# A change to a kernel

A Trainium2 kernel in raw Bass. Each change is traced through the code before it is run; then its result is given, and at the end why.

## The inputs

From the reference program:

~~~python
kernel_name = 'mk_cond_resid_d2_seqx_r8_7426c0'
~~~

The reference program's inputs, by name, type and shape:

~~~text
x: float32 [64, 32, 512]
itok_B_0_7: int32 [64]
itok_B_4_50: int32 [64]
L0_cond_W: float32 [512, 512]
L0_cond_Wr: float32 [8, 512]
L0_cond_A: float32 [8, 16, 512]
L0_cond_B: float32 [8, 512, 16]
L1_cond_A: float32 [64, 512, 16]
L1_cond_B: float32 [64, 16, 512]
~~~

## The kernel

This version passes the check below. Parts that the changes do not touch are left out, as marked.

~~~python
from contextlib import ExitStack
import concourse.bass as bass
from concourse import mybir
P = 128
F32 = mybir.dt.float32
F32R = mybir.dt.float32r
BF16 = mybir.dt.bfloat16
I32 = mybir.dt.int32
U32 = mybir.dt.uint32
ALU = mybir.AluOpType
ACT = mybir.ActivationFunctionType
LANG_BIAS = 5.0
SCALING0 = 32.0 / 16.0
WARM = 6
def two_block_kernel(nc, x, id_table, w, aw, b0, a1, b1, out, *, tokens_per_batch,
                     experts, rank, adapters):
    _, NB, K, TB = x.shape
    D = K * P
    AWN = aw.shape[2]
    H = experts * rank
    TILES = TB // P
    BPG = P // rank
    GT = BPG * tokens_per_batch
    GPB = TB // GT
    NG = NB * GPB
    CW = 32
    CT = P // CW
    BPT = CW // rank
    NT = BPT * tokens_per_batch
    assert H == P and GPB == 2 and K == 4 and TILES == 4 and TILES // 2 * AWN <= 512
    SLOTS = 2 * GPB
    with ExitStack() as ctx:
        def sb(name, shape, dt=F32):
            return ctx.enter_context(nc.sbuf_tensor(name, shape, dt))
        def psum(name):
            return ctx.enter_context(nc.psum_tensor(name, [P, 512], F32))
        def sem(name):
            return ctx.enter_context(nc.semaphore(name))
        xs = sb("xs", [P, NB, K, TB])
        x_hi, x_lo = sb("x_hi", [P, 2, K, TB], F32R), sb("x_lo", [P, 2, K, TB], F32R)
        ws = sb("ws", [P, K, K, P])
        w_hi, w_lo = sb("w_hi", [P, K, K, P], F32R), sb("w_lo", [P, K, K, P], F32R)
        aws = sb("aws", [P, K, AWN])
        b0s = sb("b0s", [P, D])
        b0_hi, b0_lo = sb("b0_hi", [P, D], F32R), sb("b0_lo", [P, D], F32R)
        rows = sb("rows", [P, SLOTS, D])
        b1s = sb("b1s", [P, NG, BPG * rank, K])
        a1_ops = sb("a1_ops", [P, SLOTS, 2, D], F32R)
        a1_hi, a1_rest = sb("a1_hi", [P, GPB, D], F32R), sb("a1_rest", [P, GPB, D])
        logits = sb("logits", [P, TILES, experts])
        top = sb("top", [P, TILES, 8])
        top_at = sb("top_at", [P, TILES, 8], U32)
# ... lines 53 to 58 left out
        picked_w = sb("picked_w", [P, TILES, 2, experts])
        gate = sb("gate", [P, TILES, experts])
        gated = sb("gated", [P, TILES, H])
        gt_hi, gt_lo = sb("gt_hi", [P, TB], F32R), sb("gt_lo", [P, TB], F32R)
        down = sb("down", [P, GPB, GT])
        down_ops = sb("down_ops", [P, SLOTS, 2, GT], F32R)
        zeros = sb("zeros", [P, 512], BF16)
# ... lines 66 to 68 left out
        own_in_half = sb("own_in_half", [P, BPG // 2])
        expert_no = sb("expert_no", [P, experts])
        part_no = sb("part_no", [P, 1], I32)
        rank_no = sb("rank_no", [P, 1], I32)
        IDS = NG + NG * BPG
        ids = sb("ids", [P, IDS + NB * TILES], I32)
        adapter_ids, language_ids = ids[:, 0:IDS], ids[:, IDS:]
        wrap = sb("wrap", [P, IDS], I32)
        wrapped = sb("wrapped", [P, IDS], I32)
        clamped = sb("clamped", [P, IDS], I32)
        row_base = sb("row_base", [P, NG], I32)
        row_at = sb("row_at", [P, NG], I32)
        is_language = sb("is_language", [P, NB, TILES, experts])
        main = [psum(f"main{i}") for i in range(4)]
        aw_ps = [psum(f"aw_ps{i}") for i in range(2)]
        side = [psum(f"side{i}") for i in range(2)]
        ids_loaded = sem("ids_loaded")
        x0_loaded = [sem(f"x0_loaded{c}") for c in range(K)]
        x_loaded = [None] + [sem(f"x_loaded{t}") for t in range(1, NB)]
        w_loaded = [sem(f"w_loaded{c}") for c in range(K)]
        aw_loaded = [sem("aw_loaded0"), sem("aw_loaded_rest")]
# ... lines 90 to 93 left out
        const_step, const_ready = sem("const_step"), sem("const_ready")
        x_lo_ready, a1_lo_ready, w_lo_ready = sem("x_lo_ready"), sem("a1_lo_ready"), sem("w_lo_ready")
        w_hi_ready, b0_hi_ready = sem("w_hi_ready"), sem("b0_hi_ready")
        x_hi_ready, a1_hi_ready, a1_packed = sem("x_hi_ready"), sem("a1_hi_ready"), sem("a1_packed")
        gt_hi_ready, down_hi_ready = sem("gt_hi_ready"), sem("down_hi_ready")
# ... lines 99 to 102 left out
        gt_lo_ready = sem("gt_lo_ready")
        down_ready, down_lo_ready = sem("down_ready"), sem("down_lo_ready")
        pads_ready = sem("pads_ready")
        gap_ready, gated_ready = sem("gap_ready"), sem("gated_ready")
        x2_ready, row_at_ready, clamped_ready = sem("x2_ready"), sem("row_at_ready"), sem("clamped_ready")
        vector_step, index_step = sem("vector_step"), sem("index_step")
        rank_ready = sem("rank_ready")
        aw_done, base_done, lora_done = sem("aw_done"), sem("base_done"), sem("lora_done")
        gt_done, down_done, up_done = sem("gt_done"), sem("down_done"), sem("up_done")
        PARTS = K * GPB
        up_banks = main[2:] + side[:1] + aw_ps + side[:1] + aw_ps
        EARLY = 5
        last_banks = main + side + aw_ps
        last_x1_banks = [main[K - 1], aw_ps[0]]
        halves = [slice(0, P // 2), slice(P // 2, P)]
        def packed(g):
            return g // GPB < NB - 1
        def h_parts(u):
            if u == 0:
                banks, n = [side[1], side[0]] + aw_ps, 1
            else:
                banks, n = aw_ps, TILES // 2
            return [(slice(i * n, (i + 1) * n), bank[:, 0:n * AWN].rearrange("p (j n) -> p j n", j=n))
                    for i, bank in enumerate(banks)]
        block = ctx.enter_context(nc.Block())
        @block.sync
        def _(sp):
            for c in range(K):
                sp.dma_start(xs[:, 0, c, :], x[:, 0, c, :]).then_inc(x0_loaded[c], 16)
            sp.dma_start(ws[:, 0], w[:, 0]).then_inc(w_loaded[0], 16)
            sp.wait_ge(x0_loaded[1], 16)
            sp.dma_start(ws[:, 1], w[:, 1]).then_inc(w_loaded[1], 16)
            sp.dma_start(ids[:], id_table).then_inc(ids_loaded, 16)
            sp.wait_ge(x0_loaded[2], 16)
            sp.dma_start(ws[:, 2], w[:, 2]).then_inc(w_loaded[2], 16)
            sp.dma_start(b0s[:], b0).then_inc(b0_loaded, 16)
            sp.wait_ge(x0_loaded[3], 16)
            sp.dma_start(ws[:, 3], w[:, 3]).then_inc(w_loaded[3], 16)
            sp.dma_start(xs[:, 1], x[:, 1]).then_inc(x_loaded[1], 16)
            def load_b1(g):
                _, ids = nc.values_load_multi_w_load_instructions(
                    clamped[0:1, NG + g * BPG:NG + (g + 1) * BPG], engines=[mybir.EngineType.SP], min_val=0,
                    max_val=adapters - 1, skip_runtime_bounds_check_because="GpSimd clamped them")
                for b, adapter in enumerate(ids):
                    sp.dma_start(b1s[:, g, b * rank:(b + 1) * rank],
                                 b1[bass.ds(adapter, 1)].rearrange("a p (r k) -> p (a r) k", k=K))\
                      .then_inc(b1_loaded[g], 16)
            sp.wait_ge(clamped_ready, 1)
            for t in range(NB):
                for g in range(t * GPB, (t + 1) * GPB):
                    load_b1(g)
                if t + 2 < NB:
                    sp.dma_start(xs[:, t + 2], x[:, t + 2]).then_inc(x_loaded[t + 2], 16)
            for t in range(NB - 1):
                for c in range(K):
                    sp.wait_ge(x2_ready, t * PARTS + (c + 1) * GPB)
                    sp.dma_start(out[:, t, c, :], xs[:, t, c, :]).then_inc(stored, 16)
            for s in range(GPB):
                n = slice(s * GT, (s + 1) * GT)
                for c in range(2, K + 1, 2):
                    sp.wait_ge(x2_ready, (NB - 1) * PARTS + s * K + c)
                    sp.dma_start(out[:, NB - 1, c - 2:c, n], xs[:, NB - 1, c - 2:c, n]).then_inc(stored, 16)
            sp.wait_ge(stored, 16 * (K * (NB - 1) + GPB * K // 2))
        @block.gpsimd
        def _(pool):
# ... lines 168 to 238 left out
        def _(act):
# ... lines 240 to 243 left out
            def round_hi(dst, src, ready):
                nc.scalar.activation(dst, src, ACT.Copy).then_inc(ready, 1)
# ... lines 246 to 248 left out
            def x_half(t, c):
                if t == 0:
                    act.wait_ge(x0_loaded[c], 16)
                elif c == 0:
                    act.wait_ge(x_loaded[t], 16)
                    if t >= 2:
                        act.wait_ge(base_done, (t - 1) * K)
                round_hi(x_hi[:, t % 2, c], xs[:, t, c], x_hi_ready)
            def a1_half(g):
                act.wait_ge(rows_loaded[g], 16)
                if g >= SLOTS:
                    act.wait_ge(up_done, PARTS * (g // GPB - 1))
                s = g % SLOTS
                if packed(g):
                    if g >= GPB:
                        act.wait_ge(a1_lo_ready, g - GPB + 1)
                    round_hi(a1_hi[:, g % GPB], rows[:, s], a1_hi_ready)
                else:
                    round_hi(a1_ops[:, s, 0], rows[:, s], a1_hi_ready)
            def pack_a1(g):
                act.wait_ge(a1_lo_ready, g + 1)
                s = g % SLOTS
                for h, own in enumerate(halves):
                    nc.scalar.activation(a1_ops[own, s, h], a1_hi[own, g % GPB], ACT.Copy)
                    last = nc.scalar.activation(a1_ops[halves[1 - h], s, h], a1_rest[own, g % GPB], ACT.Copy)
                last.then_inc(a1_packed, 1)
            def exp_gap(u):
                act.wait_ge(gap_ready, u + 1)
                nc.scalar.activation(gap_exp[:], gap[:], ACT.Exp).then_inc(exp_ready, 1)
            def gt_half(u):
                act.wait_ge(gt_done, u + 1)
                if u >= 1:
                    act.wait_ge(lora_done, u * K)
                round_hi(gt_hi[:], side[1][:], gt_hi_ready)
            def down_half(g):
                act.wait_ge(down_ready, g + 1)
                if g >= SLOTS:
                    act.wait_ge(up_done, PARTS * (g // GPB - 1))
                s = g % SLOTS
                if packed(g):
                    for to in (0, 1):
                        for h, own in enumerate(halves):
                            last = nc.scalar.activation(down_ops[halves[h ^ to], s, h, 0:GT // 2],
                                                        down[own, g % GPB, 0:GT // 2], ACT.Copy)
                        last.then_inc(down_hi_ready, 1)
                else:
                    round_hi(down_ops[:, s, 0], down[:, g % GPB], down_hi_ready)
# ... lines 296 to 299 left out
            exp_gap(0)
            act.wait_ge(b0_loaded, 16)
            round_hi(b0_hi[:], b0s[:], b0_hi_ready)
            for c in range(K):
                x_half(1, c)
            gt_half(0)
            for t in range(NB - 1):
                if t == 0:
                    for g in range(GPB):
                        a1_half(g)
                    for g in range(GPB):
                        pack_a1(g)
                exp_gap(t + 1)
                for g in range(t * GPB, (t + 1) * GPB):
                    down_half(g)
                gt_half(t + 1)
                for g in range((t + 1) * GPB, (t + 2) * GPB):
                    a1_half(g)
                if t + 2 < NB:
                    for c in range(K):
                        x_half(t + 2, c)
                    for g in range((t + 1) * GPB, (t + 2) * GPB):
# ... lines 322 to 325 left out
        def _(dve):
            steps = [0]
            def then_wait(instruction):
                steps[0] += 1
                instruction.then_inc(vector_step, 1)
                dve.wait_ge(vector_step, steps[0])
            def split_lo(dst, src, hi, ready):
                nc.vector.tensor_tensor(dst, src, hi.bitcast(F32), ALU.subtract).then_inc(ready, 1)
            def top_two(u):
                dve.wait_ge(aw_done, u + 1)
                for j, h in h_parts(u):
                    last = nc.vector.scalar_tensor_tensor(logits[:, j], is_language[:, u, j], LANG_BIAS,
                                                          h[:, :, H:AWN], ALU.mult, ALU.add)
                then_wait(last)
                for j in range(TILES):
                    last = nc.vector.max(top[:, j], logits[:, j])
                then_wait(last)
                nc.vector.tensor_tensor(gap[:], top[:, :, 1], top[:, :, 0], ALU.subtract).then_inc(gap_ready, 1)
            def pick():
                for j in range(TILES):
                    last = nc.vector.max_index(top_at[:, j], top[:, j], logits[:, j])
                then_wait(last)
                then_wait(nc.vector.tensor_tensor(
                    picked[:], top_at[:, :, 0:2].unsqueeze(3).broadcast_to([P, TILES, 2, experts]),
                    expert_no[:].unsqueeze(1).unsqueeze(1).broadcast_to([P, TILES, 2, experts]), ALU.is_equal))
            def gate_h(u):
                dve.wait_ge(exp_ready, u + 1)
                then_wait(nc.vector.tensor_scalar(denom[:], gap_exp[:], 1.0, None, ALU.add))
                then_wait(nc.vector.reciprocal(inv[:], denom[:]))
                nc.vector.tensor_scalar(weight[:, :, 0], inv[:], SCALING0, None, ALU.mult)
                then_wait(nc.vector.scalar_tensor_tensor(weight[:, :, 1], gap_exp[:], SCALING0, inv[:],
                                                         ALU.mult, ALU.mult))
                then_wait(nc.vector.tensor_tensor(
                    picked_w[:], picked[:], weight[:].unsqueeze(3).broadcast_to([P, TILES, 2, experts]), ALU.mult))
                then_wait(nc.vector.tensor_tensor(gate[:], picked_w[:, :, 0], picked_w[:, :, 1], ALU.add))
                if u >= 1:
                    dve.wait_ge(gt_done, u)
                for j, h in h_parts(u):
                    last = nc.vector.tensor_tensor(
                        gated[:, j].rearrange("p j (e r) -> p j e r", e=experts),
                        h[:, :, 0:H].rearrange("p j (e r) -> p j e r", e=experts),
                        gate[:, j].unsqueeze(3).broadcast_to([P, j.stop - j.start, experts, rank]), ALU.mult)
                    if j.stop in (TILES // 2, TILES):
                        last.then_inc(gated_ready, 1)
            def add_x1(t, c):
                dve.wait_ge(lora_done, t * K + c + 1)
                nc.vector.tensor_tensor(xs[:, t, c], main[c][:], xs[:, t, c], ALU.add).then_inc(x1_ready, 1)
            def add_x1_last(s):
                n = slice(s * GT, (s + 1) * GT)
                dve.wait_ge(lora_done, NB * K + s)
                nc.vector.tensor_tensor(xs[:, NB - 1, K - 1, n], last_x1_banks[s][:, 0:GT], xs[:, NB - 1, K - 1, n],
                                        ALU.add).then_inc(x1_ready, 1)
            def mask_down(g):
                dve.wait_ge(down_done, g + 1)
                tiles, own = (CT // 2, own_in_half) if packed(g) else (CT, own_batch)
                spread = [P, tiles, BPT, tokens_per_batch]
                nc.vector.tensor_tensor(
                    down[:, g % GPB, 0:tiles * NT].rearrange("p (j b n) -> p j b n", j=tiles, b=BPT),
                    side[g % 2][:, 0:NT].rearrange("p (b n) -> p b n", b=BPT).unsqueeze(1).broadcast_to(spread),
                    own[:].rearrange("p (j b) -> p j b", j=tiles).unsqueeze(3).broadcast_to(spread),
                    ALU.mult).then_inc(down_ready, 1)
            def down_rest(g):
                s = g % SLOTS
                if packed(g):
                    dve.wait_ge(down_hi_ready, 2 * g + 1)
                    for h, own in enumerate(halves):
                        last = nc.vector.tensor_tensor(
                            down_ops[own, s, h, GT // 2:], down[own, g % GPB, 0:GT // 2],
                            down_ops[own, s, h, 0:GT // 2].bitcast(F32), ALU.subtract)
                    last.then_inc(down_lo_ready, 1)
                else:
                    dve.wait_ge(down_hi_ready, NG - GPB + g + 1)
                    split_lo(down_ops[:, s, 1], down[:, g % GPB], down_ops[:, s, 0], down_lo_ready)
            def gt_rest(u):
                dve.wait_ge(gt_hi_ready, u + 1)
                split_lo(gt_lo[:], side[1][:], gt_hi[:], gt_lo_ready)
            def add_x2_last(s, c):
                n = slice(s * GT, (s + 1) * GT)
                dve.wait_ge(up_done, (NB - 1) * PARTS + s * K + c + 1)
                nc.vector.tensor_tensor(xs[:, NB - 1, c, n], last_banks[s * K + c][:, 0:GT], xs[:, NB - 1, c, n],
                                        ALU.add).then_inc(x2_ready, 1)
            def add_x2(t, parts):
                def one(i, part):
                    c, s = divmod(i, GPB)
                    to = xs[:, t, c, s * GT:(s + 1) * GT].rearrange("p (h n) -> p h n", h=2)
                    return nc.vector.tensor_tensor(
                        to, up_banks[i][:].rearrange("p (h q n) -> p h q n", h=2, q=2)[:, :, part], to, ALU.add)
                for i in parts:
                    dve.wait_ge(up_done, t * PARTS + i + 1)
                    last = one(i, 0)
                then_wait(last)
                for i in parts:
                    one(i, 1).then_inc(x2_ready, 1)
            def w_rest(c):
                dve.wait_ge(w_hi_ready, c)
                split_lo(w_lo[:, c], ws[:, c], w_hi[:, c], w_lo_ready)
            nc.vector.memset(zeros[:], 0.0).then_inc(zeros_ready, 1)
            for h in range(2):
                nc.vector.memset(down_ops[halves[1 - h], :, h, GT // 2:].bitcast(F32), 0.0).then_inc(pads_ready, 1)
            dve.wait_ge(const_ready, 1)
            nc.vector.tensor_scalar(rank_no[:], part_no[:], rank - 1, None, ALU.bitwise_and).then_inc(rank_ready, 1)
            dve.wait_ge(const_ready, 4)
            nc.vector.tensor_tensor(own_in_half[:], own_batch[:, 0:BPG // 2], own_batch[:, BPG // 2:],
                                    ALU.add).then_inc(vector_step, 1)
            steps[0] += 1
            def x0_rest(c):
                dve.wait_ge(x_hi_ready, c + 1)
                split_lo(x_lo[:, 0, c], xs[:, 0, c], x_hi[:, 0, c], x0_lo_ready)
            x0_rest(0)
            x0_rest(1)
            dve.wait_ge(w_loaded[0], 16)
            nc.vector.tensor_copy(w_hi[:, 0], ws[:, 0]).then_inc(w0_hi_ready, 1)
            dve.wait_ge(w0_hi_ready, 1)
            split_lo(w_lo[:, 0], ws[:, 0], w_hi[:, 0], w0_lo_ready)
            x0_rest(2)
            x0_rest(3)
            dve.wait_ge(ids_loaded, 16)
            then_wait(nc.vector.tensor_tensor(
                is_language[:].rearrange("p t j e -> p (t j) e"),
                language_ids.unsqueeze(2).broadcast_to([P, NB * TILES, experts]),
                expert_no[:].unsqueeze(1).broadcast_to([P, NB * TILES, experts]), ALU.is_equal))
            w_rest(1)
            top_two(0)
            pick()
            w_rest(2)
            w_rest(3)
            gate_h(0)
            dve.wait_ge(b0_hi_ready, 1)
            split_lo(b0_lo[:], b0s[:], b0_hi[:], b0_lo_ready)
            gt_rest(0)
            for t in range(NB):
                more = t + 1 < NB
                for c in range(K):
                    if c == 2 and t >= 1:
                        add_x2(t - 1, range(EARLY, PARTS))
                    if c == (K - 1 if t else 1) and more:
                        top_two(t + 1)
                    if more or c < K - 1:
                        add_x1(t, c)
                if more:
                    pick()
                    for g in range(t * GPB, (t + 1) * GPB):
                        mask_down(g)
                    gate_h(t + 1)
                    for g in range(t * GPB, (t + 1) * GPB):
                        down_rest(g)
                    gt_rest(t + 1)
                    for i in range(0, EARLY, 2):
                        add_x2(t, range(i, min(i + 2, EARLY)))
            add_x1_last(0)
            mask_down(NG - 2)
# ... lines 477 to 484 left out
        def _(pe):
            def base(t, c):
                if c == 0:
                    pe.wait_ge(w0_hi_ready, 1)
                else:
                    pe.wait_ge(w_hi_ready, c)
                if t >= 1:
                    if c < 2:
                        pe.wait_ge(x1_ready, (t - 1) * K + c + 1)
                    else:
                        pe.wait_ge(x2_ready, (t - 1) * PARTS + c - 1)
                base_products(t, c, main[c][:], slice(0, TB))
# ... lines 497 to 515 left out
            def lora(t, c):
                if c == 0:
                    pe.wait_ge(gt_hi_ready, t + 1)
                    pe.wait_ge(b0_hi_ready, 1)
                    pe.wait_ge(b0_lo_ready, 1)
                    pe.wait_ge(gt_lo_ready, t + 1)
                lora_products(c, main[c][:], slice(0, TB))
            def lora_products(c, out_ap, n):
                m = slice(c * P, (c + 1) * P)
                nc.tensor.matmul(out_ap, b0_hi[:, m], gt_hi[:, n], start=False, stop=False)
                nc.tensor.matmul(out_ap, b0_lo[:, m], gt_hi[:, n], start=False, stop=False)
                nc.tensor.matmul(out_ap, b0_hi[:, m], gt_lo[:, n], start=False, stop=True).then_inc(lora_done, 1)
            def base_last(s):
                pe.wait_ge(x2_ready, (NB - 2) * PARTS + (K - 2 if s == 0 else PARTS - 1))
                base_products(NB - 1, K - 1, last_x1_banks[s][:, 0:GT], slice(s * GT, (s + 1) * GT))
            def lora_last(s):
                lora_products(K - 1, last_x1_banks[s][:, 0:GT], slice(s * GT, (s + 1) * GT))
            def aw_product(u, j, k):
                h = [h[:, j - js.start] for js, h in h_parts(u) if js.start <= j < js.stop][0]
                return nc.tensor.matmul(h, xs[:, u, k, j * P:(j + 1) * P], aws[:, k], start=(k == 0), stop=(k == K - 1))
            def aw_first():
                for k in range(K):
                    if k <= 1:
                        pe.wait_ge(aw_loaded[k], 16)
                    pe.wait_ge(x0_loaded[k], 16)
                    for j in range(TILES):
                        last = aw_product(0, j, k)
                last.then_inc(aw_done, 1)
            def aw_tiles(u):
                pe.wait_ge(x_loaded[u], 16)
                pe.wait_ge(gated_ready, u * 2)
                if u >= 2:
                    pe.wait_ge(x2_ready, (u - 1) * PARTS)
                for j in range(TILES):
                    for k in range(K):
                        last = aw_product(u, j, k)
                last.then_inc(aw_done, 1)
            def gt_transposes(u):
                pe.wait_ge(gated_ready, u * 2 + 1)
                if u == 0:
                    pe.wait_ge(const_ready, 3)
                else:
                    pe.wait_ge(down_ready, u * GPB)
                for j in range(TILES):
                    if j == TILES // 2:
                        pe.wait_ge(gated_ready, u * 2 + 2)
                    last = nc.tensor.transpose(side[1][:, j * P:(j + 1) * P], gated[:, j], ident[:])
                last.then_inc(gt_done, 1)
            def down_part(g, k):
                t, s = g // GPB, g % GPB
                if t == NB - 1 and k == K - 1:
                    pe.wait_ge(x1_ready, NB * K + s)
                else:
                    pe.wait_ge(x1_ready, t * K + k + 1)
                if k == 0:
                    pe.wait_ge(b1_loaded[g], 16 * BPG)
                    if s == 1:
                        pe.wait_ge(gt_lo_ready, t + 1)
                    elif t >= 1:
                        pe.wait_ge(x2_ready, t * PARTS)
                for j in range(CT):
                    n = s * GT + j * NT
                    last = nc.tensor.matmul(side[s][j * CW:(j + 1) * CW, 0:NT], b1s[:, g, j * CW:(j + 1) * CW, k],
                                            xs[:, t, k, n:n + NT], start=(k == 0), stop=(k == K - 1),
                                            tile_position=(0, j * CW))
                if k == K - 1:
                    last.then_inc(down_done, 1)
            def up(t, i):
                bank = up_banks[i]
                c, s = divmod(i, GPB)
                g, a = t * GPB + s, (t * GPB + s) % SLOTS
                if i < GPB:
                    pe.wait_ge(a1_packed, g + 1)
                    pe.wait_ge(down_hi_ready, 2 * g + 2)
                    pe.wait_ge(down_lo_ready, g + 1)
                    pe.wait_ge(pads_ready, 2)
                if bank in main:
                    pe.wait_ge(x1_ready, t * K + main.index(bank) + 1)
                if i >= EARLY:
                    pe.wait_ge(x2_ready, t * PARTS + up_banks.index(bank) + 1)
                for h in range(2):
                    last = nc.tensor.matmul(bank[:, h * GT:(h + 1) * GT], a1_ops[:, a, h, c * P:(c + 1) * P],
                                            down_ops[:, a, h], start=True, stop=True)
                last.then_inc(up_done, 1)
            def up_last(s, c):
                g, a, m = NG - GPB + s, (NG - GPB + s) % SLOTS, slice(c * P, (c + 1) * P)
# ... lines 602 to 615 left out
            base(0, 0)
            base(0, 1)
            base(0, 2)
            gt_transposes(0)
            base(0, 3)
            for c in range(K):
                if c == 1:
                    aw_tiles(1)
                lora(0, c)
            for t in range(NB - 1):
                for k in range(K - 1):
                    down_part(t * GPB, k)
                    down_part(t * GPB + 1, k)
                down_part(t * GPB, K - 1)
                down_part(t * GPB + 1, K - 1)
                base(t + 1, 0)
                gt_transposes(t + 1)
                base(t + 1, 1)
                for i in range(EARLY):
                    up(t, i)
# ... lines 636 to 640 left out
                lora(t + 1, 2)
                if t + 2 < NB:
                    base(t + 1, 3)
                    aw_tiles(t + 2)
                    lora(t + 1, 3)
            base_last(0)
            lora_last(0)
# ... lines 648 to 656 left out
def kernel(x, itok_B_0_7, itok_B_4_50, L0_cond_W, L0_cond_Wr, L0_cond_A, L0_cond_B, L1_cond_A, L1_cond_B):
# ... lines 658 to 662 left out
    adapter, language = np.asarray(itok_B_4_50), np.asarray(itok_B_0_7)
    B, T, D = x.shape
    E, R, _ = a0.shape
    NA = a1.shape[0]
    K, TB = D // P, 512
    NB = B * T // TB
    arrays = {
        "x_t": x.reshape(NB, TB, K, P).transpose(3, 0, 2, 1),
        "id_table": np.concatenate([np.repeat(adapter.reshape(-1, P // R).T, R, axis=0),
                                    np.broadcast_to(adapter.reshape(1, B), (P, B)),
                                    np.repeat(language.reshape(-1, P // T).T, T, axis=0)], axis=1),
        "w_t": w.reshape(K, P, K, P).transpose(3, 0, 2, 1),
        "aw_t": np.concatenate([a0.reshape(E * R, D), wr]).T.reshape(K, P, -1).transpose(1, 0, 2),
        "b0_t": b0.transpose(0, 2, 1).reshape(E * R, D),
# ... lines 677 to 681 left out
    aps = [nc.dram_tensor(k, v.shape, mybir.dt.from_np(v.dtype), kind="ExternalInput").ap() for k, v in arrays.items()]
    out = nc.dram_tensor("out_t", arrays["x_t"].shape, F32, kind="ExternalOutput").ap()
# ... lines 684 to 687 left out
~~~

## The check

Each version is built for the chip and then run in the instruction-level simulator with its race detector on. The run must end, and the outputs must be finite and agree with the reference within bounds. A version can fail by a data race, a semaphore race, a deadlock, NaN or inf, wrong values, a read of memory that it has not written, or a refusal by the build. The simulator fills memory that was never written with NaN and refuses most reads of bytes that still belong to an earlier tile. The race detector takes semaphore waits and drains, with what follows from them, as order. Queue order serves between TensorE's matmuls and transposes, except in the row-tile case below; on another engine it does not order a compute instruction's write after an earlier compute instruction's read, whatever the distance. It also counts as data races, when nothing orders them, two engines on one PSUM bank and 32-partition quadrant, reads included; two matmuls from different row tiles of one tiling mode into one bank and quadrant; and two Pool instructions in which different Q7 cores both read or both write the same 16 partitions, the cores being counted from each operand's start partition. A wait on an engine's compute instruction covers its earlier compute instructions. Most reads of SBUF or PSUM bytes last written under another tensor's name are refused, padding included.

## Change 1, to the kernel above

~~~diff
--- before.py
+++ after.py
@@ -41,6 +41,7 @@
         ws = sb("ws", [P, K, K, P])
         w_hi, w_lo = sb("w_hi", [P, K, K, P], F32R), sb("w_lo", [P, K, K, P], F32R)
         aws = sb("aws", [P, K, AWN])
+        aw_hi, aw_lo = sb("aw_hi", [P, K, H], F32R), sb("aw_lo", [P, K, H], F32R)
         b0s = sb("b0s", [P, D])
         b0_hi, b0_lo = sb("b0_hi", [P, D], F32R), sb("b0_lo", [P, D], F32R)
         rows = sb("rows", [P, SLOTS, D])
@@ -59,6 +60,11 @@
         picked_w = sb("picked_w", [P, TILES, 2, experts])
         gate = sb("gate", [P, TILES, experts])
         gated = sb("gated", [P, TILES, H])
+        logits_t = sb("logits_t", [P, TILES, CW])
+        logits_b = sb("logits_b", [P, TILES, CW])
+        gate_t = sb("gate_t", [P, NB - 1, CW])
+        gate_rows = sb("gate_rows", [P, NB - 1, TB])
+        gate_dram = nc.dram_tensor("gate_rows_t", (NB - 1, experts, TB), F32, kind="Internal").ap()
         gt_hi, gt_lo = sb("gt_hi", [P, TB], F32R), sb("gt_lo", [P, TB], F32R)
         down = sb("down", [P, GPB, GT])
         down_ops = sb("down_ops", [P, SLOTS, 2, GT], F32R)
@@ -69,16 +75,20 @@
         own_in_half = sb("own_in_half", [P, BPG // 2])
         expert_no = sb("expert_no", [P, experts])
         part_no = sb("part_no", [P, 1], I32)
+        quadrant_no = sb("quadrant_no", [P, 1], I32)
         rank_no = sb("rank_no", [P, 1], I32)
         IDS = NG + NG * BPG
         ids = sb("ids", [P, IDS + NB * TILES], I32)
-        adapter_ids, language_ids = ids[:, 0:IDS], ids[:, IDS:]
+        adapter_ids, language_ids = ids[:, 0:IDS], ids[:, IDS:IDS + TILES]
+        block_language = ids[:, IDS + TILES:]
         wrap = sb("wrap", [P, IDS], I32)
         wrapped = sb("wrapped", [P, IDS], I32)
         clamped = sb("clamped", [P, IDS], I32)
         row_base = sb("row_base", [P, NG], I32)
         row_at = sb("row_at", [P, NG], I32)
-        is_language = sb("is_language", [P, NB, TILES, experts])
+        is_language = sb("is_language", [P, TILES, experts])
+        row_expert = sb("row_expert", [P, 1])
+        is_block_language = sb("is_block_language", [P, NB - 1, TILES])
         main = [psum(f"main{i}") for i in range(4)]
         aw_ps = [psum(f"aw_ps{i}") for i in range(2)]
         side = [psum(f"side{i}") for i in range(2)]
@@ -104,26 +114,27 @@
         down_ready, down_lo_ready = sem("down_ready"), sem("down_lo_ready")
         pads_ready = sem("pads_ready")
         gap_ready, gated_ready = sem("gap_ready"), sem("gated_ready")
+        aw_hi_ready, aw_lo_ready = sem("aw_hi_ready"), sem("aw_lo_ready")
+        logits_done, logits_taken = sem("logits_done"), sem("logits_taken")
+        h_done, gated_t_ready, gate_t_ready = sem("h_done"), sem("gated_t_ready"), sem("gate_t_ready")
+        gate_written = sem("gate_written")
+        gate_spread = [None] + [sem(f"gate_spread{u}") for u in range(1, NB)]
         x2_ready, row_at_ready, clamped_ready = sem("x2_ready"), sem("row_at_ready"), sem("clamped_ready")
         vector_step, index_step = sem("vector_step"), sem("index_step")
         rank_ready = sem("rank_ready")
         aw_done, base_done, lora_done = sem("aw_done"), sem("base_done"), sem("lora_done")
         gt_done, down_done, up_done = sem("gt_done"), sem("down_done"), sem("up_done")
         PARTS = K * GPB
-        up_banks = main[2:] + side[:1] + aw_ps + side[:1] + aw_ps
+        h_bank, logits_bank = aw_ps
+        up_banks = main[2:] + side + [logits_bank, h_bank] + side
         EARLY = 5
         last_banks = main + side + aw_ps
         last_x1_banks = [main[K - 1], aw_ps[0]]
         halves = [slice(0, P // 2), slice(P // 2, P)]
         def packed(g):
             return g // GPB < NB - 1
-        def h_parts(u):
-            if u == 0:
-                banks, n = [side[1], side[0]] + aw_ps, 1
-            else:
-                banks, n = aw_ps, TILES // 2
-            return [(slice(i * n, (i + 1) * n), bank[:, 0:n * AWN].rearrange("p (j n) -> p j n", j=n))
-                    for i, bank in enumerate(banks)]
+        def h_parts():
+            return [(j, bank[:, 0:AWN]) for j, bank in enumerate([side[1], side[0]] + aw_ps)]
         block = ctx.enter_context(nc.Block())
         @block.sync
         def _(sp):
@@ -147,16 +158,35 @@
                     sp.dma_start(b1s[:, g, b * rank:(b + 1) * rank],
                                  b1[bass.ds(adapter, 1)].rearrange("a p (r k) -> p (a r) k", k=K))\
                       .then_inc(b1_loaded[g], 16)
-            sp.wait_ge(clamped_ready, 1)
-            for t in range(NB):
-                for g in range(t * GPB, (t + 1) * GPB):
-                    load_b1(g)
-                if t + 2 < NB:
-                    sp.dma_start(xs[:, t + 2], x[:, t + 2]).then_inc(x_loaded[t + 2], 16)
-            for t in range(NB - 1):
+            def spread_gates(u):
+                sp.wait_ge(gate_t_ready, u)
+                sp.dma_start(gate_dram[u - 1].rearrange("e (q i) -> q e i", i=CW), gate_t[:, u - 1])\
+                  .then_inc(gate_written, 16)
+                sp.wait_ge(gate_written, 16 * u)
+                sp.dma_start(gate_rows[:, u - 1], gate_dram[u - 1].unsqueeze(1).broadcast_to([experts, rank, TB]))\
+                  .then_inc(gate_spread[u], 16)
+            def store(t):
                 for c in range(K):
                     sp.wait_ge(x2_ready, t * PARTS + (c + 1) * GPB)
                     sp.dma_start(out[:, t, c, :], xs[:, t, c, :]).then_inc(stored, 16)
+            sp.wait_ge(clamped_ready, 1)
+            load_b1(0)
+            sp.dma_start(xs[:, 2], x[:, 2]).then_inc(x_loaded[2], 16)
+            load_b1(1)
+            spread_gates(1)
+            sp.wait_ge(down_done, GPB)
+            load_b1(2)
+            load_b1(3)
+            sp.dma_start(xs[:, 3], x[:, 3]).then_inc(x_loaded[3], 16)
+            spread_gates(2)
+            load_b1(4)
+            load_b1(5)
+            store(0)
+            spread_gates(3)
+            load_b1(6)
+            load_b1(7)
+            store(1)
+            store(2)
             for s in range(GPB):
                 n = slice(s * GT, (s + 1) * GT)
                 for c in range(2, K + 1, 2):
@@ -262,6 +292,7 @@
                 if packed(g):
                     if g >= GPB:
                         act.wait_ge(a1_lo_ready, g - GPB + 1)
+                        act.wait_ge(a1_packed, g - GPB + 1)
                     round_hi(a1_hi[:, g % GPB], rows[:, s], a1_hi_ready)
                 else:
                     round_hi(a1_ops[:, s, 0], rows[:, s], a1_hi_ready)
@@ -276,10 +307,13 @@
                 act.wait_ge(gap_ready, u + 1)
                 nc.scalar.activation(gap_exp[:], gap[:], ACT.Exp).then_inc(exp_ready, 1)
             def gt_half(u):
-                act.wait_ge(gt_done, u + 1)
-                if u >= 1:
+                if u == 0:
+                    act.wait_ge(gt_done, 1)
+                    round_hi(gt_hi[:], side[1][:], gt_hi_ready)
+                else:
+                    act.wait_ge(gated_t_ready, u)
                     act.wait_ge(lora_done, u * K)
-                round_hi(gt_hi[:], side[1][:], gt_hi_ready)
+                    round_hi(gt_hi[:], h_bank[:], gt_hi_ready)
             def down_half(g):
                 act.wait_ge(down_ready, g + 1)
                 if g >= SLOTS:
@@ -300,21 +334,25 @@
             exp_gap(0)
             act.wait_ge(b0_loaded, 16)
             round_hi(b0_hi[:], b0s[:], b0_hi_ready)
+            act.wait_ge(aw_loaded[0], 16)
+            act.wait_ge(aw_loaded[1], 16)
+            round_hi(aw_hi[:], aws[:, :, 0:H], aw_hi_ready)
             for c in range(K):
                 x_half(1, c)
             gt_half(0)
+            exp_gap(1)
+            for g in range(GPB):
+                a1_half(g)
+            for g in range(GPB):
+                pack_a1(g)
             for t in range(NB - 1):
-                if t == 0:
-                    for g in range(GPB):
-                        a1_half(g)
-                    for g in range(GPB):
-                        pack_a1(g)
-                exp_gap(t + 1)
                 for g in range(t * GPB, (t + 1) * GPB):
                     down_half(g)
-                gt_half(t + 1)
+                if t + 2 < NB:
+                    exp_gap(t + 2)
                 for g in range((t + 1) * GPB, (t + 2) * GPB):
                     a1_half(g)
+                gt_half(t + 1)
                 if t + 2 < NB:
                     for c in range(K):
                         x_half(t + 2, c)
@@ -331,24 +369,37 @@
                 dve.wait_ge(vector_step, steps[0])
             def split_lo(dst, src, hi, ready):
                 nc.vector.tensor_tensor(dst, src, hi.bitcast(F32), ALU.subtract).then_inc(ready, 1)
-            def top_two(u):
-                dve.wait_ge(aw_done, u + 1)
-                for j, h in h_parts(u):
-                    last = nc.vector.scalar_tensor_tensor(logits[:, j], is_language[:, u, j], LANG_BIAS,
-                                                          h[:, :, H:AWN], ALU.mult, ALU.add)
-                then_wait(last)
+            def top_two(logit):
                 for j in range(TILES):
-                    last = nc.vector.max(top[:, j], logits[:, j])
+                    last = nc.vector.max(top[:, j], logit(j))
                 then_wait(last)
                 nc.vector.tensor_tensor(gap[:], top[:, :, 1], top[:, :, 0], ALU.subtract).then_inc(gap_ready, 1)
-            def pick():
+            def token_logits():
+                dve.wait_ge(aw_done, 1)
+                for j, h in h_parts():
+                    last = nc.vector.scalar_tensor_tensor(logits[:, j], is_language[:, j], LANG_BIAS, h[:, H:AWN],
+                                                          ALU.mult, ALU.add)
+                then_wait(last)
+            def block_logits(u):
+                dve.wait_ge(logits_done, u)
+                nc.vector.scalar_tensor_tensor(
+                    logits_t[:], is_block_language[:, u - 1].unsqueeze(2).broadcast_to([P, TILES, CW]), LANG_BIAS,
+                    logits_bank[:, 0:P].rearrange("p (b i) -> p b i", b=TILES), ALU.mult, ALU.add)\
+                    .then_inc(logits_taken, 1)
+                dve.wait_ge(logits_taken, u)
+                then_wait(nc.vector.transpose(logits_b[:], logits_t[:]))
+            def logit_0(j):
+                return logits[:, j]
+            def logit_b(b):
+                return logits_b[:, b, CW - experts:CW]
+            def pick(logit):
                 for j in range(TILES):
-                    last = nc.vector.max_index(top_at[:, j], top[:, j], logits[:, j])
+                    last = nc.vector.max_index(top_at[:, j], top[:, j], logit(j))
                 then_wait(last)
                 then_wait(nc.vector.tensor_tensor(
                     picked[:], top_at[:, :, 0:2].unsqueeze(3).broadcast_to([P, TILES, 2, experts]),
                     expert_no[:].unsqueeze(1).unsqueeze(1).broadcast_to([P, TILES, 2, experts]), ALU.is_equal))
-            def gate_h(u):
+            def gates(u):
                 dve.wait_ge(exp_ready, u + 1)
                 then_wait(nc.vector.tensor_scalar(denom[:], gap_exp[:], 1.0, None, ALU.add))
                 then_wait(nc.vector.reciprocal(inv[:], denom[:]))
@@ -359,14 +410,20 @@
                     picked_w[:], picked[:], weight[:].unsqueeze(3).broadcast_to([P, TILES, 2, experts]), ALU.mult))
                 then_wait(nc.vector.tensor_tensor(gate[:], picked_w[:, :, 0], picked_w[:, :, 1], ALU.add))
                 if u >= 1:
-                    dve.wait_ge(gt_done, u)
-                for j, h in h_parts(u):
+                    nc.vector.transpose(gate_t[:, u - 1], gate[:].rearrange("p b e -> p (b e)")).then_inc(
+                        gate_t_ready, 1)
+            def gate_h():
+                for j, h in h_parts():
                     last = nc.vector.tensor_tensor(
-                        gated[:, j].rearrange("p j (e r) -> p j e r", e=experts),
-                        h[:, :, 0:H].rearrange("p j (e r) -> p j e r", e=experts),
-                        gate[:, j].unsqueeze(3).broadcast_to([P, j.stop - j.start, experts, rank]), ALU.mult)
-                    if j.stop in (TILES // 2, TILES):
+                        gated[:, j].rearrange("p (e r) -> p e r", e=experts),
+                        h[:, 0:H].rearrange("p (e r) -> p e r", e=experts),
+                        gate[:, j].unsqueeze(2).broadcast_to([P, experts, rank]), ALU.mult)
+                    if j + 1 in (TILES // 2, TILES):
                         last.then_inc(gated_ready, 1)
+            def gate_h_t(u):
+                dve.wait_ge(h_done, u)
+                dve.wait_ge(gate_spread[u], 16)
+                nc.vector.tensor_tensor(h_bank[:], h_bank[:], gate_rows[:, u - 1], ALU.mult).then_inc(gated_t_ready, 1)
             def add_x1(t, c):
                 dve.wait_ge(lora_done, t * K + c + 1)
                 nc.vector.tensor_tensor(xs[:, t, c], main[c][:], xs[:, t, c], ALU.add).then_inc(x1_ready, 1)
@@ -398,7 +455,9 @@
                     split_lo(down_ops[:, s, 1], down[:, g % GPB], down_ops[:, s, 0], down_lo_ready)
             def gt_rest(u):
                 dve.wait_ge(gt_hi_ready, u + 1)
-                split_lo(gt_lo[:], side[1][:], gt_hi[:], gt_lo_ready)
+                if u >= 1:
+                    dve.wait_ge(lora_done, u * K)
+                split_lo(gt_lo[:], (h_bank if u else side[1])[:], gt_hi[:], gt_lo_ready)
             def add_x2_last(s, c):
                 n = slice(s * GT, (s + 1) * GT)
                 dve.wait_ge(up_done, (NB - 1) * PARTS + s * K + c + 1)
@@ -424,6 +483,10 @@
                 nc.vector.memset(down_ops[halves[1 - h], :, h, GT // 2:].bitcast(F32), 0.0).then_inc(pads_ready, 1)
             dve.wait_ge(const_ready, 1)
             nc.vector.tensor_scalar(rank_no[:], part_no[:], rank - 1, None, ALU.bitwise_and).then_inc(rank_ready, 1)
+            nc.vector.tensor_scalar(quadrant_no[:], part_no[:], CW - 1, None, ALU.bitwise_and).then_inc(vector_step, 1)
+            steps[0] += 1
+            dve.wait_ge(vector_step, steps[0])
+            then_wait(nc.vector.tensor_scalar(row_expert[:], quadrant_no[:], float(experts - CW), None, ALU.add))
             dve.wait_ge(const_ready, 4)
             nc.vector.tensor_tensor(own_in_half[:], own_batch[:, 0:BPG // 2], own_batch[:, BPG // 2:],
                                     ALU.add).then_inc(vector_step, 1)
@@ -440,36 +503,51 @@
             x0_rest(2)
             x0_rest(3)
             dve.wait_ge(ids_loaded, 16)
+            nc.vector.tensor_tensor(
+                is_block_language[:].rearrange("p u b -> p (u b)"), block_language,
+                row_expert[:].broadcast_to([P, (NB - 1) * TILES]), ALU.is_equal).then_inc(vector_step, 1)
+            steps[0] += 1
             then_wait(nc.vector.tensor_tensor(
-                is_language[:].rearrange("p t j e -> p (t j) e"),
-                language_ids.unsqueeze(2).broadcast_to([P, NB * TILES, experts]),
-                expert_no[:].unsqueeze(1).broadcast_to([P, NB * TILES, experts]), ALU.is_equal))
+                is_language[:], language_ids.unsqueeze(2).broadcast_to([P, TILES, experts]),
+                expert_no[:].unsqueeze(1).broadcast_to([P, TILES, experts]), ALU.is_equal))
             w_rest(1)
-            top_two(0)
-            pick()
+            token_logits()
+            top_two(logit_0)
+            pick(logit_0)
             w_rest(2)
             w_rest(3)
-            gate_h(0)
+            gates(0)
+            gate_h()
             dve.wait_ge(b0_hi_ready, 1)
             split_lo(b0_lo[:], b0s[:], b0_hi[:], b0_lo_ready)
+            dve.wait_ge(aw_hi_ready, 1)
+            split_lo(aw_lo[:], aws[:, :, 0:H], aw_hi[:], aw_lo_ready)
+            block_logits(1)
+            top_two(logit_b)
             gt_rest(0)
+            pick(logit_b)
             for t in range(NB):
                 more = t + 1 < NB
                 for c in range(K):
                     if c == 2 and t >= 1:
                         add_x2(t - 1, range(EARLY, PARTS))
-                    if c == (K - 1 if t else 1) and more:
-                        top_two(t + 1)
                     if more or c < K - 1:
                         add_x1(t, c)
                 if more:
-                    pick()
                     for g in range(t * GPB, (t + 1) * GPB):
                         mask_down(g)
-                    gate_h(t + 1)
+                    if t == 0:
+                        gates(1)
+                    if t + 2 < NB:
+                        block_logits(t + 2)
+                        top_two(logit_b)
+                        pick(logit_b)
                     for g in range(t * GPB, (t + 1) * GPB):
                         down_rest(g)
+                    gate_h_t(t + 1)
                     gt_rest(t + 1)
+                    if t + 2 < NB:
+                        gates(t + 2)
                     for i in range(0, EARLY, 2):
                         add_x2(t, range(i, min(i + 2, EARLY)))
             add_x1_last(0)
@@ -526,39 +604,54 @@
                 nc.tensor.matmul(out_ap, b0_lo[:, m], gt_hi[:, n], start=False, stop=False)
                 nc.tensor.matmul(out_ap, b0_hi[:, m], gt_lo[:, n], start=False, stop=True).then_inc(lora_done, 1)
             def base_last(s):
-                pe.wait_ge(x2_ready, (NB - 2) * PARTS + (K - 2 if s == 0 else PARTS - 1))
+                pe.wait_ge(x2_ready, (NB - 2) * PARTS + up_banks.index(last_x1_banks[s]) + 1)
                 base_products(NB - 1, K - 1, last_x1_banks[s][:, 0:GT], slice(s * GT, (s + 1) * GT))
             def lora_last(s):
                 lora_products(K - 1, last_x1_banks[s][:, 0:GT], slice(s * GT, (s + 1) * GT))
-            def aw_product(u, j, k):
-                h = [h[:, j - js.start] for js, h in h_parts(u) if js.start <= j < js.stop][0]
-                return nc.tensor.matmul(h, xs[:, u, k, j * P:(j + 1) * P], aws[:, k], start=(k == 0), stop=(k == K - 1))
             def aw_first():
                 for k in range(K):
                     if k <= 1:
                         pe.wait_ge(aw_loaded[k], 16)
                     pe.wait_ge(x0_loaded[k], 16)
+                    for j, h in h_parts():
+                        last = nc.tensor.matmul(h, xs[:, 0, k, j * P:(j + 1) * P], aws[:, k], start=(k == 0),
+                                                stop=(k == K - 1))
+                last.then_inc(aw_done, 1)
+            def logits_product(u):
+                pe.wait_ge(x_loaded[u], 16)
+                if u == 1:
+                    pe.wait_ge(gated_ready, 2)
+                elif u == 2:
+                    pe.wait_ge(logits_taken, 1)
+                else:
+                    pe.wait_ge(x2_ready, (u - 3) * PARTS + up_banks.index(logits_bank) + 1)
+                for k in range(K):
                     for j in range(TILES):
-                        last = aw_product(0, j, k)
-                last.then_inc(aw_done, 1)
-            def aw_tiles(u):
-                pe.wait_ge(x_loaded[u], 16)
-                pe.wait_ge(gated_ready, u * 2)
-                if u >= 2:
-                    pe.wait_ge(x2_ready, (u - 1) * PARTS)
-                for j in range(TILES):
-                    for k in range(K):
-                        last = aw_product(u, j, k)
-                last.then_inc(aw_done, 1)
-            def gt_transposes(u):
-                pe.wait_ge(gated_ready, u * 2 + 1)
-                if u == 0:
-                    pe.wait_ge(const_ready, 3)
-                else:
-                    pe.wait_ge(down_ready, u * GPB)
+                        last = nc.tensor.matmul(logits_bank[j * CW:(j + 1) * CW, 0:P], aws[:, k, AWN - CW:AWN],
+                                                xs[:, u, k, j * P:(j + 1) * P], start=(k == 0), stop=(k == K - 1),
+                                                tile_position=(0, j * CW))
+                last.then_inc(logits_done, 1)
+            def h_product(u):
+                s = u % 2
+                pe.wait_ge(aw_hi_ready, 1)
+                pe.wait_ge(aw_lo_ready, 1)
+                if u == 1:
+                    pe.wait_ge(gated_ready, 2)
+                else:
+                    pe.wait_ge(x2_ready, (u - 2) * PARTS + up_banks.index(h_bank) + 1)
+                for k in range(K):
+                    nc.tensor.matmul(h_bank[:], aw_hi[:, k], x_hi[:, s, k], start=(k == 0), stop=False)
+                for k in range(K):
+                    nc.tensor.matmul(h_bank[:], aw_lo[:, k], x_hi[:, s, k], start=False, stop=False)
+                for k in range(K):
+                    last = nc.tensor.matmul(h_bank[:], aw_hi[:, k], x_lo[:, s, k], start=False, stop=(k == K - 1))
+                last.then_inc(h_done, 1)
+            def gt_transposes():
+                pe.wait_ge(gated_ready, 1)
+                pe.wait_ge(const_ready, 3)
                 for j in range(TILES):
                     if j == TILES // 2:
-                        pe.wait_ge(gated_ready, u * 2 + 2)
+                        pe.wait_ge(gated_ready, 2)
                     last = nc.tensor.transpose(side[1][:, j * P:(j + 1) * P], gated[:, j], ident[:])
                 last.then_inc(gt_done, 1)
             def down_part(g, k):
@@ -569,10 +662,10 @@
                     pe.wait_ge(x1_ready, t * K + k + 1)
                 if k == 0:
                     pe.wait_ge(b1_loaded[g], 16 * BPG)
-                    if s == 1:
-                        pe.wait_ge(gt_lo_ready, t + 1)
-                    elif t >= 1:
+                    if t >= 1:
                         pe.wait_ge(x2_ready, t * PARTS)
+                    elif s == 1:
+                        pe.wait_ge(gt_lo_ready, 1)
                 for j in range(CT):
                     n = s * GT + j * NT
                     last = nc.tensor.matmul(side[s][j * CW:(j + 1) * CW, 0:NT], b1s[:, g, j * CW:(j + 1) * CW, k],
@@ -591,7 +684,11 @@
                     pe.wait_ge(pads_ready, 2)
                 if bank in main:
                     pe.wait_ge(x1_ready, t * K + main.index(bank) + 1)
-                if i >= EARLY:
+                if bank is logits_bank:
+                    pe.wait_ge(logits_taken, min(t + 2, NB - 1))
+                if bank is h_bank:
+                    pe.wait_ge(gt_lo_ready, t + 2)
+                if up_banks.index(bank) < i:
                     pe.wait_ge(x2_ready, t * PARTS + up_banks.index(bank) + 1)
                 for h in range(2):
                     last = nc.tensor.matmul(bank[:, h * GT:(h + 1) * GT], a1_ops[:, a, h, c * P:(c + 1) * P],
@@ -616,11 +713,10 @@
             base(0, 0)
             base(0, 1)
             base(0, 2)
-            gt_transposes(0)
+            logits_product(1)
+            gt_transposes()
             base(0, 3)
             for c in range(K):
-                if c == 1:
-                    aw_tiles(1)
                 lora(0, c)
             for t in range(NB - 1):
                 for k in range(K - 1):
@@ -628,8 +724,10 @@
                     down_part(t * GPB + 1, k)
                 down_part(t * GPB, K - 1)
                 down_part(t * GPB + 1, K - 1)
+                if t + 2 < NB:
+                    logits_product(t + 2)
                 base(t + 1, 0)
-                gt_transposes(t + 1)
+                h_product(t + 1)
                 base(t + 1, 1)
                 for i in range(EARLY):
                     up(t, i)
@@ -641,7 +739,6 @@
                 lora(t + 1, 2)
                 if t + 2 < NB:
                     base(t + 1, 3)
-                    aw_tiles(t + 2)
                     lora(t + 1, 3)
             base_last(0)
             lora_last(0)
@@ -670,7 +767,9 @@
         "x_t": x.reshape(NB, TB, K, P).transpose(3, 0, 2, 1),
         "id_table": np.concatenate([np.repeat(adapter.reshape(-1, P // R).T, R, axis=0),
                                     np.broadcast_to(adapter.reshape(1, B), (P, B)),
-                                    np.repeat(language.reshape(-1, P // T).T, T, axis=0)], axis=1),
+                                    np.repeat(language[:TB // T].reshape(-1, P // T).T, T, axis=0),
+                                    np.repeat(language.reshape(NB, TB // P, P // T).transpose(1, 0, 2)[:, 1:], T, axis=0)
+                                    .reshape(P, -1)], axis=1),
         "w_t": w.reshape(K, P, K, P).transpose(3, 0, 2, 1),
         "aw_t": np.concatenate([a0.reshape(E * R, D), wr]).T.reshape(K, P, -1).transpose(1, 0, 2),
         "b0_t": b0.transpose(0, 2, 1).reshape(E * R, D),
~~~

### Trace

1. The hunks, in order.
- New SBUF: `aw_hi`, `aw_lo`, `logits_t`, `logits_b`, `gate_t`, `gate_rows`, `quadrant_no`, `row_expert`, `is_block_language`; DRAM `gate_dram`; `ids` is re-sliced.
- New semaphores; `h_bank = aw_ps[0]`, `logits_bank = aw_ps[1]`; `up_banks` = main2, main3, side0, side1, logits, h, side0, side1.
- SP: `spread_gates`, `store`, a new issue order.
- ACT: an `a1_packed` wait, `gt_half` reads `h_bank`, `aw_hi` is rounded, calls are reordered.
- DVE: `block_logits`, `gates`, `gate_h_t`, a `lora_done` wait, new constants, a new order.
- PE: `base_last`, `logits_product`, `h_product`, waits in `down_part` and `up`; `aw_tiles` goes.
- Host: the language columns of `id_table`.

2. Sizes. `load_b1(7)` gives NG 8, NB 4. `itok_B_0_7` and `SCALING0 = 32.0 / 16.0` point to experts 8, rank 16; then BPG 8, GT 256, T 32, AWN 136, and TILES·experts = 32 = CW, the width of `gate_t[:, u - 1]`. The printed SBUF tensors came to about 164 KiB; about 11.5 KiB is added, against about 208 KiB.

3. Does the language bias land on the right element? `logits_bank[32j + r, i]` is `aws` column 104 + r against token 128j + i, so experts sit at r = 24..31. `row_expert` = (p & 31) − 24 is the expert there and negative elsewhere. The host array is (tile, block 1..3, batch), repeated 32 times along axis 0: partition p holds tile p // 32, 12 columns, the width of `ids[:, IDS + TILES:]`. Column i belongs to batch i // 32, as `"p (b i) -> p b i"` reads it. The indices agree.

4. The transposes. The Trainium skill, "VectorE: DVE Perf Modes", states that this transpose works in 32×32 blocks. So `logits_b[32j + i, b, r]` is token 128j + 32b + i, and `logit_b` takes r = 24..31. `gate_t[32j + 8b + e, i]` has partition 8q + e with q = 4j + b; the store view `"e (q i) -> q e i"` puts it at token 32q + i. The reload repeats row e 16 times, giving partition 16e + r, the row order of `aw_hi` columns. Both DMAs have equal element counts on differently shaped sides (16·8·32 against 128·32), with 128-byte and 2 KiB runs; the values match.

5. Operands and accumulation. `gate_h_t`, `block_logits` and `gt_rest` each have one PSUM input and 4-byte outputs. The four logits groups each own a quadrant and carry `start=(k == 0)`; the Trainium skill, "PSUM — Partial Sum Buffer", states that groups in different quadrants of a bank are independent. All use row position 0. `h_product` is one group of 12 matmuls over 512 columns.

6. `logits_bank` over time. u=1 waits `gated_ready` 2, the last read in `gate_h`. u=2 waits `logits_taken` 1. `up(0, 4)` waits `logits_taken` 2. u=3 waits `x2_ready` 5, the second read of part 4. `up(1, 4)` waits 3. `up(2, 4)` waits only 3 again: is the read in `add_x2(1, ..4)` ordered before it? `down_part` at t=2 waits `x2_ready` 16 earlier on PE, which closes it.

7. `h_bank`. `h_product(1)` waits `gated_ready` 2; then `h_done` → `gate_h_t` → `gated_t_ready` → `gt_half` → `gt_hi_ready` → `gt_rest` → `gt_lo_ready` t+2 → `up(t, 5)`. `h_product(2)` waits `x2_ready` 6, `h_product(3)` 14, `base_last(1)` 22, each the count of part 5. `base_last(0)` gives 18, as the old K − 2 did. One engine at a time touches the bank.

8. `side`. `up(t, 2)` and `up(t, 3)` follow `up(t, 1)`, which waits `down_lo_ready` 2t+2, issued after both `mask_down`. `up(t, 6)` and `up(t, 7)` wait `x2_ready` 8t+3 and 8t+4. `down_part` waits 8t for both s from t=1, and `gt_lo_ready` 1 for side1 at t=0. At t=3 it waits 24, beyond every `add_x2` read. The waits of `up_last` are left out.

9. `x_hi`, `x_lo`, `xs`. `h_product` has no wait for them itself and follows `base(t + 1, 0)`; the waits in `base_products` are left out, as is the writer of `x_lo`. Overwrite: `x_half(3, 0)` waits `base_done` 8, and `h_product(1)` precedes `base(1, 1)` on PE, so it is covered. `add_x1(u, c)` waits `lora_done`, later than `logits_product(u)`. `aw_hi` follows both `aw_loaded` waits, and `aw_lo` follows `aw_hi_ready`.

10. DVE against itself. `vector_step`: `quadrant_no` 1, `row_expert` 2, `own_in_half` 3, `is_block_language` 4, `is_language` 5, waited at 1, 2, 5; each wait equals all increments issued. The routing order is pick 1, gates 1, logits 2, pick 2, gates 2, logits 3, pick 3, gates 3, so `picked` is consumed before it is rewritten. `logits_t`, `logits_b`, `top`, `top_at` are rewritten after a `then_wait` covering their reads. `gate` is read by a transpose with no wait, but the next `gates` passes five `then_wait` before it writes. `gap` for u+1 follows `exp_ready` u+1, and `exp_gap(u + 1)` waits `gap_ready` u+2, issued after `gates(u)`.

11. ACT against itself. `a1_half(2)` rewrites `a1_hi[:, 0]` that `pack_a1(0)` read; `a1_packed` 1 closes it, and g=4 waits 3. g=6, 7 write `a1_ops` after `up_done` 16. `gt_hi` and `gt_lo` wait `lora_done` 4u.

12. The gate DMAs. `gate_written` is waited at 16u before the reload and before the next increment is issued, so one DMA at a time counts. `gate_t`, `gate_dram`, `gate_rows` have a slice per u and `gate_spread` a semaphore per u.

13. Is there a cycle? `spread_gates(1)` needs `gates(1)`, after `mask_down(1)`, which needs b1 groups 0 and 1, already issued. `logits_product(2)` needs `x_loaded[2]`, issued before that. `gate_h_t(1)` needs `h_done` 1, which PE issues before `up(0, 0)`. `gt_half(1)` follows `exp_gap(2)` (needs `top_two`, ahead of `down_rest`) and `a1_half(2)`, `a1_half(3)`. `spread_gates(2)` needs `gates(2)`, after `gt_rest(1)`. `store(0)` needs `x2_ready` 8, reached in DVE trip t=1 from `up(0, 7)`, with nothing owed by later SP lines. `gates(3)` needs `gate_spread[2]` and `x_loaded[3]`, both earlier on SP. `gate_h_t(3)` and groups 6, 7 depend on SP lines ahead of `store(1)`. `a1_half(4)` waits `up_done` 8, from the trip before. The Pool order (`gather`, `split_a1`) is left out; the printed waits form no cycle.

14. Weighing. No fault follows from the printed lines. The riskiest new access is the reuse of `h_bank` by `up(t, 5)` and the next `h_product`, closed by `pe.wait_ge(gt_lo_ready, t + 2)` and the `x2_ready` wait at 6 and 14. The remaining doubt is the builder's handling of the two gate DMA shapes and of the 3-D transpose. The version is expected to pass.

Verdict before the run: it passes the check (chance of passing: 80 in 100).

### Result

The version passed the check.

## Why change 1 passed

A near version failed with a data race:

~~~text
RaceCondition: Single-core race (core 0)
WRITE(a1_hi) without proper synchronization with prior op READ(a1_hi) which is Activation instruction #22, but this WRITE is only synchronized with Activation instructions through #21.
Prior Instruction I-721 : ACT Activation wait:S[a1_lo_ready]>=1 out=[dt.float32r@a1_ops_set:[[4096, 64], [1, 512]]] in=[dt.float32r@a1_hi_set:[[1024, 64], [1, 512]], 0, 1, 0] func=ActivationFunctionType.Copy 
Current Instruction I-744 : ACT Activation wait:S[a1_lo_ready]>=1 out=[dt.float32r@a1_hi_set:[[1024, 128], [1, 512]]] in=[dt.float32@rows_set+1024:[[2048, 128], [1, 512]], 0, 1, 0] func=ActivationFunctionType.Copy  update:S[a1_hi_ready]++1
~~~

From that version to this one:

~~~diff
--- before.py
+++ after.py
@@ -293,4 +293,5 @@
                     if g >= GPB:
                         act.wait_ge(a1_lo_ready, g - GPB + 1)
+                        act.wait_ge(a1_packed, g - GPB + 1)
                     round_hi(a1_hi[:, g % GPB], rows[:, s], a1_hi_ready)
                 else:
~~~

The weakest place was `a1_hi`, which has two slots: `pack_a1(g)` reads `a1_hi[own, g % GPB]`, and `a1_half(g + 2)` rewrites that slot, both on ScalarE. The deciding rule is the check's, and the message reports a case of it: outside TensorE, queue order does not order a compute instruction's write after an earlier compute instruction's read.

The old kernel had no such wait and was covered by a chain. `exp_gap(1)` came after `pack_a1`, and `exp_ready` → `gate_h(1)` → `gated_ready` → `gt_transposes(1)` → `gt_done` was waited on by `gt_half(1)` before `a1_half(2)`. The change moves `exp_gap(1)` ahead of the packs and `gt_half(t + 1)` behind `a1_half`, so that chain is gone.

`act.wait_ge(a1_packed, g - GPB + 1)` replaces it: g=2 waits 1, g=3 waits 2, g=4 waits 3, g=5 waits 4, each the increment on the last copy of the pack that read the slot.

Without that line, I-721 (64 partitions, `a1_hi` to `a1_ops`) is the first copy of `pack_a1(0)`. I-744 reads `rows_set+1024`, slot 2, so it is `a1_half(2)`. Its own waits are `rows_loaded[2]` and `a1_lo_ready>=1`, and neither follows the pack. Its order reaches #21, likely `a1_half(1)`, one short of the read at #22. What a chip would do without the wait: not run.

The trace in hindsight. Step 11 decided it: "`a1_packed` 1 closes it, and g=4 waits 3". It did not say which old chain the wait replaces, and step 14 ranked `h_bank` as the riskiest place instead.

Step 10 is false in "passes five `then_wait` before it writes": four precede the write of `gate` (`denom`, `inv`, `weight`, `picked_w`); the fifth is that write. The order still holds.

Step 2 inferred experts 8 and rank 16 from names. Steps 8, 9 and 13 rested on left-out lines (`up_last`, `base_products`, the `x_lo` writer, the Pool order).

The result settles, for the build and the simulator, the two gate DMA shapes, the 3-D transpose and those unseen waits.

To carry over. When calls on ScalarE are reordered, take each buffer that ScalarE reads and later rewrites, and find the semaphore chain that ordered the write after the read before the move. Check that the chain, or a direct wait on the reader's increment, still stands afterwards.
